# Bidirectional selective state-space block with top-two expert layer over sixteen sequences

A Trainium2 kernel in raw Bass, and a series of changes to it. Each change is traced through the code, then its result is given.

The kernel walks over 16 sequences, and each sequence has a forward and a backward unit of 16 steps (`STEPS`), four state quarters times four channel blocks. In a step, Pool's `times_b` forms the input term in `h`, ScalarE's `decays` prepares `decay` and `copy_bc` fills `b_all` and `c_all`, VectorE's `scan` runs the recurrence and multiplies by `c_all`, and TensorE's `sum_states` adds the states into `y_ps`. The preparation of the following units (projections, convolution, softplus into `dt` and `u`) and the closing work of the previous sequence are threaded into the same steps, while the first turn also builds the expert matrices in `v_ps`. `h`, `decay`, `b_all`, `bc_ps` and `scaled_row` rotate over four or two slots. Order, also between dependent instructions of one engine, rests mostly on counting semaphores, most of whose thresholds are computed from the sequence, the unit `un` or the step.

## The inputs

The reference program's inputs, by name, type and shape:

~~~text
L0_attn_img_patches: float32 [16, 256, 256]
L0_attn_w_in: float32 [256, 256]
L0_attn_b_in: float32 [256]
L0_attn_fm_in_w: float32 [1024, 256]
L0_attn_fm_conv_w: float32 [512, 4]
L0_attn_fm_conv_b: float32 [512]
L0_attn_fm_xproj_w: float32 [160, 512]
L0_attn_fm_dt_w: float32 [512, 128]
L0_attn_fm_dt_b: float32 [512]
L0_attn_fm_A_log: float32 [512, 16]
L0_attn_fm_D: float32 [512]
L0_attn_fm_out_w: float32 [256, 512]
L0_attn_bm_in_w: float32 [1024, 256]
L0_attn_bm_conv_w: float32 [512, 4]
L0_attn_bm_conv_b: float32 [512]
L0_attn_bm_xproj_w: float32 [160, 512]
L0_attn_bm_dt_w: float32 [512, 128]
L0_attn_bm_dt_b: float32 [512]
L0_attn_bm_A_log: float32 [512, 16]
L0_attn_bm_D: float32 [512]
L0_attn_bm_out_w: float32 [256, 512]
L0_attn_ln_g: float32 [256]
L0_attn_ln_b: float32 [256]
L0_attn_w_out: float32 [256, 256]
L0_attn_b_out: float32 [256]
L0_ffn_gate_w: float32 [8, 256]
L0_ffn_W: float32 [256, 256]
L0_ffn_atoms: float32 [64, 2048]
L0_ffn_expert_atom_weights: float32 [8, 64]
L0_ffn_importance: float32 [8, 2048]
L0_ffn_mask_idx: int32 [2048]
L0_c: float32 [16, 256]
L0_wmod: float32 [256, 1536]
~~~

## The kernel

This version passes the check below. Parts that the changes do not touch are left out, as marked.

~~~python
from contextlib import ExitStack
import concourse.bass as bass
from concourse import mybir
F32 = mybir.dt.float32
BF16 = mybir.dt.bfloat16
I32 = mybir.dt.int32
ALU = mybir.AluOpType
ACT = mybir.ActivationFunctionType
AX_X = mybir.AxisListType.X
P = 128
N_SEQ, T, D = 16, 256, 256
DI, DS, TAPS, DTR = 512, 16, 4, 128
FB = D // P
JB = DI // P
TT = T // P
SQ = 4
NQ = DS // SQ
STEPS = NQ * JB
E, A, NS = 8, 64, 2048
NCH = NS // P
EPS = 1e-5
SP = 5
LN_MARGIN = 2.0 ** -29
FWD, BWD = 0, 1
SMALL = 32 * 3
CW, CB, DB, DD, AL, PER_DIR = 0, 16, 20, 24, 28, 28 + JB * DS
BI = 2 * PER_DIR
LG, LB, GW = BI + FB, BI + 2 * FB, BI + 3 * FB
N_SMALL = GW + FB * E
SA, CA, GA, SB_, CB_, GB = range(6)
def build(nc, x, smalls, w_in, in_w, xproj, dt_w, out_w, w_out, w_ffn, b_out, eaw, atoms, imp, idx, c_in, wmod, out):
    rows_dram = nc.dram_tensor("mod_rows_scratch", [N_SEQ, 2, D], F32).ap()
    cols_dram = nc.dram_tensor("mod_cols_scratch", [N_SEQ, P, 12], F32).ap()
    x_seq = x.rearrange("b (t p) f -> b p t f", p=P)
    out_seq = out.rearrange("b (t p) f -> b p t f", p=P)
    with ExitStack() as ctx:
        def sb(name, shape, dt=F32):
            return ctx.enter_context(nc.sbuf_tensor(name, shape, dt))
        def ps(name, shape):
            return ctx.enter_context(nc.psum_tensor(name, shape, F32))
        def sem(name):
            return ctx.enter_context(nc.semaphore(name))
# ... lines 43 to 108 left out
        def late_view(i):
            return late[:, i, :].rearrange("p (t f) -> p t f", f=D)
# ... lines 111 to 146 left out
        conv_step = sem("conv_step")
        xi_ready = sem("xi_ready")
        bc_split = sem("bc_split")
        sp_made = sem("sp_made")
        sp_step = sem("sp_step")
        dt_ready = sem("dt_ready")
        u_ready = sem("u_ready")
        bc_made = sem("bc_made")
        bc_copied = sem("bc_copied")
        exp_done = sem("exp_done")
        w_done = sem("w_done")
        scan_done = sem("scan_done")
        decay_reset = sem("decay_reset")
        p_done = sem("p_done")
        sum_done = sem("sum_done")
        y_done = sem("y_done")
        r_made = sem("r_made")
        r_stats = sem("r_stats")
        r_pow = sem("r_pow")
        r_normed = sem("r_normed")
        r_turned = sem("r_turned")
        r_scaled = sem("r_scaled")
        attn_made = sem("attn_made")
        x1_step = sem("x1_step")
        lg_made = sem("lg_made")
# ... lines 172 to 183 left out
        block = ctx.enter_context(nc.Block())
        def at_least(eng, s, value):
            if not isinstance(value, int) or value > 0:
                eng.wait_ge(s, value)
        def scan_order(ap, d):
            flat = ap.rearrange("p s t -> p (s t)")
            return flat if d == FWD else flat[:, ::-1]
        TURN_USE, IN_USE = 0, 1
        X_USE, Z_USE, XP_USE, DT_USE = (2, 9), (4, 11), (6, 13), (7, 14)
        def a_use(m, use):
            return 16 * m + use
        def a_bank(use):
            return a_ps[:, use % 2, :].rearrange("p (a t) -> p a t", t=T)
        def col(d, at, n=1):
            return small[:, d * PER_DIR + at:d * PER_DIR + at + n]
        N_W = 14
        LOADED = 16 * N_W
# ... lines 201 to 207 left out
            def load_x(m):
                at_least(sp, x_normed, m)
                sp.dma_start(x_in[:], x_seq[bass.ds(m, 1)].rearrange("o p t f -> (o p) t f")).then_inc(x_loaded, 16)
            def load_mod(m):
                at_least(sp, a_read, 16 * (m - 1) + 1)
                sp.dma_start(mod_p[:], cols_dram[bass.ds(m, 1)].rearrange("o p c -> (o p) c")).then_inc(mod_p_loaded, 16)
# ... lines 214 to 221 left out
            def store(m):
                at_least(sp, fin_step, 2 * (m + 1))
                sp.dma_start(out_seq[bass.ds(m, 1)].rearrange("o p t f -> (o p) t f"), acc).then_inc(stored, 16)
# ... lines 225 to 249 left out
        def _(pool):
# ... lines 251 to 259 left out
            pool.affine_select(out=ident[:], in_=ident[:], compare_op=ALU.not_equal, fill=1.0, base=0,
                               pattern=[[-1, P]], channel_multiplier=1)
            for part in range(3):
                if part:
                    pool.wait_ge(pool_init, 2 + part)
                pool.affine_select(out=sel[:], in_=sel[:], compare_op=ALU.not_equal, fill=1.0, base=-32 * part,
                                   pattern=[[-1, 32], [0, P]], channel_multiplier=1).then_inc(pool_init, 1)
            pool.wait_ge(pool_init, 5)
            for e in range(E):
                last = pool.memset(rank[:, :, e:e + 1], float(E - e))
            last.then_inc(consts_ready, 1)
            def norm_pow(m):
                pool.wait_ge(x_stats, 3 * m + 2)
                at_least(pool, x_normed, m)
                pool.tensor_tensor(x_rstd[:], x_var[:], minus_half[:], ALU.pow).then_inc(x_pow, 1)
            def softplus(m, d, part):
                un = 2 * m + d
                if part == 1:
                    pool.wait_ge(sp_step, SP * un + 1)
                    pool.tensor_tensor(u[d][:], sp_e[:], u[d][:], ALU.subtract).then_inc(sp_step, 1)
                elif part == 2:
                    pool.wait_ge(sp_step, SP * un + 5)
                    pool.tensor_tensor(dt[d][:], u[d][:], dt[d][:], ALU.add).then_inc(dt_ready, 1)
                else:
                    pool.wait_ge(dt_ready, un + 1)
                    pool.wait_ge(xi_ready, un + 1)
                    pool.tensor_tensor(u[d][:], dt[d][:], xi[d][:], ALU.mult).then_inc(u_ready, 1)
            def times_b(n, d, k):
                un, q, j = 2 * n + d, k // JB, k % JB
                s = STEPS * un + k
                if k == 0:
                    pool.wait_ge(u_ready, un + 1)
                    if isinstance(n, int) and n == 0 and d == 0:
                        pool.wait_ge(pe_init, 4)
                if j == 0:
                    pool.wait_ge(bc_copied, 4 * (NQ * un + q) + 2)
                at_least(pool, sum_done, s - 3)
                pool.tensor_tensor(h[:, k % 4], u[d][:, j:j + 1, :].broadcast_to([P, SQ, T]), b_all[:, q % 2],
                                   ALU.mult).then_inc(w_done, 1)
            def finish_pow(m, which):
                pool.wait_ge(r_stats, 6 * m + 3 * which + 2)
                pool.tensor_tensor(r_rstd[:], r_var[:], minus_half[:], ALU.pow).then_inc(r_pow, 1)
            def last_sums(m, part):
                if part == 0:
                    pool.wait_ge(ffn_read, 10 * (m + 1))
                    pool.tensor_tensor(acc, acc, gates_bc[:, 1:2, :].broadcast_to([P, TT, D]), ALU.mult)\
                        .then_inc(fin_step, 1)
                else:
                    pool.wait_ge(fin_step, 2 * m + 1)
                    pool.tensor_tensor(acc, acc, x1, ALU.add).then_inc(fin_step, 1)
            def turn(n, more, before):
                for d in (FWD, BWD):
                    for k in range(STEPS):
                        times_b(n, d, k)
                        if 11 <= k < 14 and (d == FWD or more):
                            softplus(n + d, 1 - d, k - 10)
                        if d == FWD and more and k == 4:
                            norm_pow(n + 1)
                        if d == FWD and before and k in (6, 13):
                            finish_pow(n - 1, int(k == 13))
                        if d == BWD and before and k == 15:
                            last_sums(n - 1, 0)
                            last_sums(n - 1, 1)
            norm_pow(0)
            for part in range(1, 4):
                softplus(0, FWD, part)
            turn(0, True, False)
            with pool.Fori(1, N_SEQ - 1) as n:
                turn(n, True, True)
            turn(N_SEQ - 1, False, True)
            finish_pow(N_SEQ - 1, 0)
            finish_pow(N_SEQ - 1, 1)
            last_sums(N_SEQ - 1, 0)
            last_sums(N_SEQ - 1, 1)
        @block.scalar
        def _(act):
            act.wait_ge(w_loaded, LOADED)
# ... lines 337 to 344 left out
            def normalise_x(m):
                act.wait_ge(x_stats, 3 * m + 3)
                act.wait_ge(x_loaded, 16 * (m + 1))
                for t in range(TT):
                    last = act.activation(x_norm[:, t, :], x_in[:, t, :], ACT.Identity,
                                          bias=x_off[:, t:t + 1], scale=x_rstd[:, t:t + 1])
                last.then_inc(x_normed, 1)
# ... lines 352 to 359 left out
            def keep_h0(m):
                at_least(act, r_made, m)
                act.activation(h0_keep[:], h0_t[:], ACT.Copy).then_inc(kept, 1)
            def gelu(m):
                at_least(act, kept, m)
                act.wait_ge(a_made, 16 * m + 2)
                for f in range(FB):
                    last = act.activation(h0_t[:, f, :], a_bank(IN_USE)[:, f, :], ACT.Gelu,
                                          bias=small[:, BI + f:BI + f + 1])
                last.then_inc(a_read, 1)
# ... lines 370 to 377 left out
            def silu_z(m, d, c):
                un = 2 * m + d
                act.wait_ge(a_made, a_use(m, Z_USE[d]) + c + 1)
                if c == 0:
                    at_least(act, y_done, un - 1)
                act.activation(z[d][:, 2 * c:2 * c + 2, :], a_bank(Z_USE[d] + c), ACT.Silu).then_inc(a_read, 1)
            def silu_xi(m, d):
                act.wait_ge(conv_step, TAPS * (2 * m + d + 1))
                act.activation(xi[d][:], xi[d][:], ACT.Silu).then_inc(xi_ready, 1)
            def copy_xproj(m, d):
                un = 2 * m + d
                bank = a_ps[:, XP_USE[d] % 2, :]
                act.wait_ge(a_made, a_use(m, XP_USE[d]) + 1)
                at_least(act, bc_split, 2 * un)
                at_least(act, bc_made, STEPS * (un - 1))
                act.activation(bc_raw[:], bank[0:SMALL, T:2 * T], ACT.Copy)
                act.activation(bc[d][:], bank[0:SMALL, T:2 * T], ACT.Copy)
                act.activation(dtr_t[:], bank[:, 0:T], ACT.Copy).then_inc(a_read, 1)
            def take_dt(m, d, c):
                un = 2 * m + d
                bank = a_bank(DT_USE[d] + c)
                act.wait_ge(a_made, a_use(m, DT_USE[d]) + c + 1)
                if c == 0:
                    at_least(act, u_ready, un - 1)
                    at_least(act, sp_step, SP * un)
                for jj in range(2):
                    j = 2 * c + jj
                    act.activation(dt[d][:, j, :], bank[:, jj, :], ACT.Relu, bias=col(d, DB + j))
                    last = act.activation(sp_e[:, j, :], bank[:, jj, :], ACT.Abs, bias=col(d, DB + j))
                last.then_inc(a_read, 1)
            def exp_ln(m, d):
                act.wait_ge(a_read, a_use(m, DT_USE[d]) + 2)
                act.activation(sp_e[:], sp_e[:], ACT.Exp, scale=-1.0).then_inc(sp_made, 1)
                act.wait_ge(sp_made, 2 * (2 * m + d) + 1)
                act.activation(sp_l[:], sp_e[:], ACT.Ln, bias=1.0).then_inc(sp_made, 1)
            def copy_bc(n, d, q, r):
                g = NQ * (2 * n + d) + q
                act.wait_ge(bc_made, 4 * g + r + 1)
                if r == 0:
                    at_least(act, w_done, JB * (g - 1))
                if r == 2:
                    at_least(act, p_done, JB * (g - 1))
                dst = (b_all if r < 2 else c_all)[:, q % 2, 2 * (r % 2):2 * (r % 2) + 2, :]
                act.activation(dst, bc_ps[:, r % 2, :].rearrange("p (a t) -> p a t", t=T), ACT.Copy)\
                    .then_inc(bc_copied, 1)
            def decays(n, d, k):
                un, q, j = 2 * n + d, k // JB, k % JB
                s = STEPS * un + k
                if k == 0:
                    act.wait_ge(dt_ready, un + 1)
# ... lines 428 to 435 left out
            def normalise(m, which):
                act.wait_ge(r_stats, 6 * m + 3 * which + 3)
                for t in range(TT):
                    src = v_ps[:, 0, t * D:(t + 1) * D] if which == 0 else x1[:, t, :]
                    last = act.activation(r_norm[:, t, :], src, ACT.Identity,
                                          bias=r_off[:, t:t + 1], scale=r_rstd[:, t:t + 1])
                last.then_inc(r_normed, 1)
# ... lines 443 to 456 left out
            def gap(m):
                act.wait_ge(gate_step, 12 * m + 8)
                act.activation(soft[:, 1, :], soft[:, 0, :], ACT.Exp).then_inc(gap_made, 1)
            def copy_expert(e):
# ... lines 461 to 463 left out
                act.activation(experts[:, :, e * D:(e + 1) * D],
                               v_ps[:, e % 2, :].rearrange("p (f r) -> p f r", r=D), ACT.Copy)\
                    .then_inc(v_free if e == E - 1 else expert_read, 1)
            def turn(n, more, before):
                first_turn = isinstance(n, int) and n == 0
                for d in (FWD, BWD):
                    unit_follows = d == FWD or more
                    for k in range(STEPS):
                        decays(n, d, k)
                        q, r = (k // JB, 2 + k % JB) if k % JB < 2 else (k // JB + 1, k % JB - 2)
                        if q < NQ:
                            copy_bc(n, d, q, r)
                        elif unit_follows:
                            copy_bc(n + d, 1 - d, 0, r)
                        if unit_follows:
                            m, o = n + d, 1 - d
                            if k == 2:
                                silu_xi(m, o)
                            if k == 3:
                                silu_z(m, o, 0)
                                silu_z(m, o, 1)
                            if k == 5:
                                copy_xproj(m, o)
                            if k in (7, 8):
                                take_dt(m, o, k - 7)
                            if k == 9:
                                exp_ln(m, o)
                        if more and k in (12, 13):
                            copy_xi(n + 1, d, k - 12)
                        if d == FWD:
                            if more and k == 6:
                                normalise_x(n + 1)
                            if more and k == 9:
                                modulate(n + 1)
                            if k == 10:
                                keep_h0(n)
                            if more and k == 10:
                                gelu(n + 1)
                            if before and k == 8:
                                normalise(n - 1, 0)
                            if before and k == 11:
                                affine(n - 1, 0)
                            if before and k == 15:
                                normalise(n - 1, 1)
                        elif before:
                            if k == 2:
                                affine(n - 1, 1)
                            if k == 5:
                                gap(n - 1)
                        if first_turn and STEPS * d + k >= 6 and k % 4 == 2:
                            copy_expert(4 * d + k // 4 - 1)
                if first_turn:
                    copy_expert(E - 1)
# ... lines 517 to 543 left out
        def _(pe):
# ... lines 545 to 568 left out
            def turn_x(m):
                pe.wait_ge(x_normed, m + 1)
                at_least(pe, a_read, 16 * m - 1)
                if isinstance(m, int) and m == 0:
                    pe.wait_ge(dve_init, 8)
                for t in range(TT):
                    for f in range(FB):
                        last = pe.transpose(a_ps[:, 0, f * T + t * P:f * T + (t + 1) * P],
                                            x_norm[:, t, f * P:(f + 1) * P], ident[:])
                last.then_inc(a_made, 1)
            def input_projection(m):
                pe.wait_ge(a_read, 16 * m + 1)
                for o in range(FB):
                    for f in range(FB):
                        last = pe.matmul(a_ps[:, 1, o * T:(o + 1) * T], w_in_sb[:, f, o * P:(o + 1) * P],
                                         h_t[:, f, :], start=(f == 0), stop=(f == FB - 1))
                last.then_inc(a_made, 1)
            def inner(m, d, which, c):
                use = (X_USE, Z_USE)[which][d] + c
                pe.wait_ge(a_read, max(a_use(0, use) - 1, IN_USE + 1) + 16 * m)
                for jj in range(2):
                    o = which * DI + (2 * c + jj) * P
                    for f in range(FB):
                        last = pe.matmul(a_ps[:, use % 2, jj * T:(jj + 1) * T], in_w_sb[:, d, f, o:o + P],
                                         h0_t[:, f, :], start=(f == 0), stop=(f == FB - 1))
                last.then_inc(a_made, 1)
# ... lines 595 to 603 left out
            def dt_projection(m, d, c):
# ... lines 605 to 610 left out
                last.then_inc(a_made, 1)
            def spread(n, d, q, r):
                un = 2 * n + d
                g = NQ * un + q
                if q == 0 and r == 0:
                    pe.wait_ge(bc_split, 2 * (un + 1))
                at_least(pe, bc_copied, 4 * g + r - 1)
                for i in range(2):
                    row = (0 if r < 2 else DS) + SQ * q + 2 * (r % 2) + i
                    last = pe.matmul(bc_ps[:, r % 2, i * T:(i + 1) * T], sel[:, row, :], bc[d][:],
                                     start=True, stop=True)
                last.then_inc(bc_made, 1)
            def sum_states(n, d, k):
                un, q, j = 2 * n + d, k // JB, k % JB
                s = STEPS * un + k
                pe.wait_ge(p_done, s + 1)
                if k == 0:
                    at_least(pe, y_done, un)
                if q == 0:
                    if isinstance(n, int) and un == 0 and k == 0:
                        pe.wait_ge(diag_ready, 1)
                    pe.matmul(y_ps[:, j, :], diag_d[:, d, j, :], xi[d][:, j, :], start=(j % 2 == 0), stop=False,
                              skip_group_check=True)
                for i in range(SQ):
                    last = pe.matmul(y_ps[:, j, :], ident[:], h[:, k % 4, i, :], start=False,
                                     stop=(q == NQ - 1 and i == SQ - 1), skip_group_check=True)
                last.then_inc(sum_done, 1)
# ... lines 638 to 668 left out
            def logits(m):
                pe.wait_ge(r_scaled, 2 * m + 2)
                for t in range(TT):
                    for f in range(FB):
                        last = pe.matmul(v_ps[:, 1, t * E:(t + 1) * E], h2_t[:, f, t * P:(t + 1) * P],
                                         small[:, GW + f * E:GW + (f + 1) * E], start=(f == 0), stop=(f == FB - 1))
                last.then_inc(lg_made, 1)
            def ffn(m, c):
                t, part = c // 5, c % 5
                width = 2 * D if part < 4 else D
                if c == 1:
                    pe.wait_ge(gate_step, 12 * m + 1)
                if c >= 2:
                    pe.wait_ge(ffn_read, 10 * m + c - 1)
                for f in range(FB):
                    last = pe.matmul(v_ps[:, c % 2, 0:width], h2_t[:, f, t * P:(t + 1) * P],
                                     experts[:, f, 2 * D * part:2 * D * part + width],
                                     start=(f == 0), stop=(f == FB - 1))
                last.then_inc(ffn_made, 1)
            def expert_chunk(i):
                e, c = i // NCH, i % NCH
                pe.wait_ge(hot_made, i + 1)
                if c == 0 and e >= 2:
                    pe.wait_ge(expert_read, e - 1)
                for f in range(FB):
                    last = pe.matmul(v_ps[:, e % 2, f * D:(f + 1) * D], col_hot[:, c, f * P:(f + 1) * P],
                                     scaled_row[:, i % 4, :], start=(c == 0 and f == 0), stop=(c == NCH - 1),
                                     skip_group_check=True)
                last.then_inc(hot_used, 1)
            def turn(n, more, before):
                first_turn = isinstance(n, int) and n == 0
                for d in (FWD, BWD):
                    unit_follows = d == FWD or more
                    for k in range(STEPS):
                        if first_turn:
                            for i in range(4):
                                expert_chunk(4 * (STEPS * d + k) + i)
                        q, r = (k // JB + 2, 0) if k % JB == 3 else (k // JB + 1, k % JB + 1)
                        if q < NQ:
                            spread(n, d, q, r)
                        elif unit_follows:
                            spread(n + d, 1 - d, q - NQ, r)
                        if unit_follows:
                            m, o = n + d, 1 - d
                            if k in (0, 1):
                                inner(m, o, 1, k)
                            if k == 3:
                                x_projection(m, o)
                            if k in (5, 6):
                                dt_projection(m, o, k - 5)
                        if more and k in (10, 11):
                            inner(n + 1, d, 0, k - 10)
                        if d == FWD:
                            if more and k == 7:
                                turn_x(n + 1)
                            if more and k == 9:
                                input_projection(n + 1)
                            if before:
                                if k in (2, 3):
                                    join(n - 1, k - 2)
                                if k == 8:
                                    turn_r(n - 1, 0)
                                if k == 10:
                                    attention_out(n - 1)
                                if k == 15:
                                    turn_r(n - 1, 1)
                        elif before:
                            if k == 2:
                                logits(n - 1)
                            if 3 <= k < 13:
                                ffn(n - 1, k - 3)
                        sum_states(n, d, k)
            turn_x(0)
            input_projection(0)
            for which in range(2):
                for c in range(2):
                    inner(0, FWD, which, c)
            x_projection(0, FWD)
            for c in range(2):
                dt_projection(0, FWD, c)
            for c in range(2):
                inner(0, BWD, 0, c)
            for r in range(4):
                spread(0, FWD, 0, r)
            spread(0, FWD, 1, 0)
            turn(0, True, False)
            with pe.Fori(1, N_SEQ - 1) as n:
                turn(n, True, True)
            turn(N_SEQ - 1, False, True)
            m = N_SEQ - 1
            join(m, 0)
            join(m, 1)
            turn_r(m, 0)
            attention_out(m)
            turn_r(m, 1)
            logits(m)
            for c in range(10):
                ffn(m, c)
        @block.vector
        def _(dve):
            dve.wait_ge(w_loaded, LOADED)
            dve.tensor_reduce(eaw_s[:, 0:1], eaw_sb[:], AX_X, ALU.max, negate=True).then_inc(dve_init, 1)
            dve.wait_ge(act_init, 2)
            dve.reciprocal(eaw_s[:, 2:3], eaw_s[:, 1:2]).then_inc(dve_init, 1)
            dve.wait_ge(dve_init, 2)
            dve.tensor_scalar(eaw_sb[:], eaw_sb[:], eaw_s[:, 2:3], None, ALU.mult).then_inc(dve_init, 1)
            dve.wait_ge(pe_init, 1)
            dve.tensor_copy(c_t[:], v_ps[:, 0, 0:FB * N_SEQ].rearrange("p (f b) -> p f b", b=N_SEQ))\
# ... lines 777 to 781 left out
            sign = late[0:N_SEQ, 7, :].rearrange("p (g f) -> p g f", f=D)
            dve.tensor_scalar(sign, raw, 0.0, 2.0, ALU.is_ge, ALU.mult).then_inc(dve_start, 1)
            dve.tensor_scalar(mod_rows, raw, -1.0, None, ALU.mult).then_inc(dve_init, 1)
            dve.wait_ge(dve_init, 6)
            dve.tensor_tensor(mod_rows, mod_rows, raw, ALU.max).then_inc(dve_init, 1)
            dve.wait_ge(dve_start, 1)
            dve.tensor_scalar(sign, sign, 1.0, None, ALU.subtract).then_inc(dve_start, 1)
# ... lines 789 to 794 left out
            dve.scalar_tensor_tensor(out=mod_rows, in0=mod_rows, scalar=0.25, in1=sign,
                                     op0=ALU.max, op1=ALU.mult).then_inc(dve_init, 1)
            def chain(ins, count):
                ins.then_inc(dve_start, 1)
                dve.wait_ge(dve_start, count)
            def first_norm(m, part):
                if part == 0:
                    dve.wait_ge(x_loaded, 16 * (m + 1))
# ... lines 803 to 811 left out
                    dve.wait_ge(x_aggr, m + 1)
                    dve.tensor_scalar(x_var[:], x_mv[:, :, 1], EPS, None, ALU.add).then_inc(x_stats, 1)
                else:
                    dve.wait_ge(x_pow, m + 1)
                    dve.scalar_tensor_tensor(out=x_off[:], in0=x_mv[:, :, 0], scalar=-1.0, in1=x_rstd[:],
                                             op0=ALU.mult, op1=ALU.mult).then_inc(x_stats, 1)
            def finish_norm(m, which, part):
                base = 6 * m + 3 * which
                if part == 0:
                    if which == 0:
                        dve.wait_ge(r_made, m + 1)
# ... lines 823 to 829 left out
                    dve.memset(spare[:], 0.0)
                    for t in range(TT):
                        last = dve.bn_aggr(r_mv[:, t, :], r_st[:, t, :])
                    last.then_inc(r_aggr, 1)
                    dve.wait_ge(r_aggr, 2 * m + which + 1)
                    dve.tensor_scalar(r_var[:], r_mv[:, :, 1], EPS, None, ALU.add).then_inc(r_stats, 1)
                else:
                    dve.wait_ge(r_pow, 2 * m + which + 1)
                    dve.scalar_tensor_tensor(out=r_off[:], in0=r_mv[:, :, 0], scalar=-1.0, in1=r_rstd[:],
                                             op0=ALU.mult, op1=ALU.mult).then_inc(r_stats, 1)
            def reset_decay(d, buf):
                first_token = 0 if d == FWD else T - 1
                dve.memset(decay[:, buf, :, first_token:first_token + 1], 0.0).then_inc(decay_reset, 1)
            def scan(n, d, k):
                un, q, j = 2 * n + d, k // JB, k % JB
                s = STEPS * un + k
                dve.wait_ge(exp_done, s + 1)
                dve.wait_ge(w_done, s + 1)
                if k < 2:
                    dve.wait_ge(decay_reset, 2 * un + k + 1)
                row = scan_order(h[:, k % 4], d)
                dve.tensor_tensor_scan(row, scan_order(decay[:, k % 2], d), row, 0.0, ALU.mult, ALU.add)\
                    .then_inc(scan_done, 1)
                if j == 0:
                    dve.wait_ge(bc_copied, 4 * (NQ * un + q) + 4)
                dve.wait_ge(scan_done, s + 1)
                dve.tensor_tensor(h[:, k % 4], h[:, k % 4], c_all[:, q % 2], ALU.mult).then_inc(p_done, 1)
                if k >= STEPS - 2:
                    reset_decay(1 - d, k % 2)
            def conv(m, d, layer):
                un = 2 * m + d
                if layer == 0:
                    dve.wait_ge(a_read, 16 * m + (4 if d == FWD else 11))
                    at_least(dve, sum_done, STEPS * (un - 2) + JB)
                else:
                    dve.wait_ge(conv_step, TAPS * un + layer)
                for j in range(JB):
                    at = layer if d == FWD else TAPS - 1 - layer
                    src = x_pad[d][:, j, at:at + T]
                    w = col(d, CW + TAPS * j + layer)
                    if layer == 0:
                        last = dve.tensor_scalar(xi[d][:, j, :], src, w, col(d, CB + j), ALU.mult, ALU.add)
                    else:
                        last = dve.scalar_tensor_tensor(out=xi[d][:, j, :], in0=src, scalar=w,
                                                         in1=xi[d][:, j, :], op0=ALU.mult, op1=ALU.add)
                last.then_inc(conv_step, 1)
            def rounded(m, d):
                un = 2 * m + d
                dve.wait_ge(sp_made, 2 * un + 1)
                at_least(dve, w_done, STEPS * (un - 1))
                dve.tensor_scalar(u[d][:], sp_e[:], 1.0, 1.0, ALU.add, ALU.subtract).then_inc(sp_step, 1)
            def log1p(m, d):
                un = 2 * m + d
                dve.wait_ge(sp_step, SP * un + 2)
                dve.wait_ge(sp_made, 2 * un + 2)
                dve.scalar_tensor_tensor(out=u[d][:], in0=sp_l[:], scalar=-LN_MARGIN, in1=u[d][:],
                                         op0=ALU.add, op1=ALU.add).then_inc(sp_step, 1)
                dve.scalar_tensor_tensor(out=sp_e[:], in0=sp_e[:], scalar=-2.0, in1=sp_e[:],
                                         op0=ALU.add, op1=ALU.mult).then_inc(sp_step, 1)
                dve.wait_ge(sp_step, SP * un + 4)
                dve.scalar_tensor_tensor(out=u[d][:], in0=sp_e[:], scalar=-0.5, in1=u[d][:],
                                         op0=ALU.mult, op1=ALU.max).then_inc(sp_step, 1)
            def split_bc(m, d):
                un = 2 * m + d
                q1, q2 = slice(32, 64), slice(64, 96)
                dve.wait_ge(a_read, 16 * m + (7 if d == FWD else 14))
                dve.tensor_tensor(bc_rest[q2, :], bc_raw[q2, :], bc[d][q2, :], ALU.subtract)
                dve.tensor_tensor(bc_mid[q2, :], bc_raw[q2, :], bc[d][q2, :], ALU.subtract)
                dve.tensor_tensor(bc[d][q1, :], bc_raw[q1, :], bc[d][q1, :], ALU.subtract).then_inc(bc_split, 1)
                dve.wait_ge(bc_split, 2 * un + 1)
                dve.tensor_tensor(bc[d][q2, :], bc_rest[q2, :], bc_mid[q2, :], ALU.subtract).then_inc(bc_split, 1)
            def gate_y(n, d):
                un = 2 * n + d
                dve.wait_ge(sum_done, STEPS * (un + 1))
                at_least(dve, r_made, n)
                if isinstance(n, int) and n == 0:
                    dve.wait_ge(mod_stored, 32)
                dve.tensor_tensor(y_t[d][:], y_ps[:], z[d][:], ALU.mult).then_inc(y_done, 1)
            def residual(m):
                dve.wait_ge(attn_made, m + 1)
                dve.wait_ge(res_loaded, 48 * (m + 1))
                dve.tensor_tensor(x1, v_ps[:, 0, :].rearrange("p (t f) -> p t f", f=D),
                                  gates_bc[:, 0:1, :].broadcast_to([P, TT, D]), ALU.mult).then_inc(x1_step, 1)
                dve.wait_ge(x1_step, 2 * m + 1)
                dve.tensor_tensor(x1, x1, x_res, ALU.add).then_inc(x1_step, 1)
            def gates(m, part):
                base = 12 * m
                done = [0]
                def step(ins):
                    done[0] += 1
                    ins.then_inc(gate_step, 1)
                    dve.wait_ge(gate_step, base + done[0])
                def best(src, v, which):
# ... lines 923 to 925 left out
                    step(dve.tensor_tensor(hot[:, which], hot[:, which], rank[:], ALU.mult))
                    dve.tensor_reduce(top[:, 2 + v, :], hot[:, which], AX_X, ALU.max).then_inc(gate_aux, 1)
                    dve.wait_ge(gate_aux, 2 * m + which + 1)
                    return rank[:], top[:, 2 + v, :, None].broadcast_to(wide)
                if part == 0:
# ... lines 931 to 936 left out
                    dve.scalar_tensor_tensor(out=lg2[:], in0=hot[:, 0], scalar=-1000.0, in1=lg[:],
                                             op0=ALU.mult, op1=ALU.add).then_inc(gate_aux2, 1)
                    dve.wait_ge(gate_aux2, 4 * m + 2)
                    a, b = best(lg2[:], 1, 1)
                    dve.tensor_tensor(hot[:, 1], a, b, ALU.is_equal)
                    step(dve.tensor_tensor(soft[:, 0, :], top[:, 1, :], top[:, 0, :], ALU.subtract))
                else:
# ... lines 944 to 952 left out
                    dve.wait_ge(gate_aux2, 4 * m + 3)
                    dve.tensor_tensor(gate[:], hot[:, 0], hot[:, 1], ALU.add).then_inc(gate_aux2, 1)
                    dve.wait_ge(gate_aux2, 4 * m + 4)
                    step(dve.tensor_copy(soft[:, 2, :], soft[:, 0, :]))
            def weigh(m, c):
# ... lines 958 to 961 left out
                if part == 4:
                    dve.tensor_tensor(acc[:, t, :], v_ps[:, c % 2, 0:D], acc[:, t, :], ALU.add).then_inc(ffn_read, 1)
                    if t == TT - 1:
                        dve.wait_ge(ffn_read, 10 * (m + 1))
                        dve.sem_inc(v_free, 1)
                    return
                e = 2 * part
                src, g = v_ps[:, c % 2, 0:D], gate[:, t, e:e + 1]
                if part == 0:
                    dve.tensor_scalar(acc[:, t, :], src, g, None, ALU.mult).then_inc(acc_step, 1)
                else:
                    dve.scalar_tensor_tensor(out=acc[:, t, :], in0=src, scalar=g, in1=acc[:, t, :],
                                             op0=ALU.mult, op1=ALU.add).then_inc(acc_step, 1)
                dve.wait_ge(acc_step, 8 * m + 4 * t + part + 1)
                dve.scalar_tensor_tensor(out=acc[:, t, :], in0=v_ps[:, c % 2, D:2 * D], scalar=gate[:, t, e + 1:e + 2],
                                         in1=acc[:, t, :], op0=ALU.mult, op1=ALU.add).then_inc(ffn_read, 1)
            def scaled_rows(i):
                e, c = i // NCH, i % NCH
                if i >= 4:
                    dve.wait_ge(hot_used, i - 3)
                dve.tensor_scalar(scaled_row[:, i % 4, :], iota_f[:], rc_f[:, 0, c:c + 1],
                                  weighted[:, c, e:e + 1], ALU.is_equal, ALU.mult).then_inc(hot_made, 1)
            reset_decay(FWD, 0)
            reset_decay(FWD, 1)
            first_norm(0, 0)
            first_norm(0, 1)
            for layer in range(TAPS):
                conv(0, FWD, layer)
            split_bc(0, FWD)
            rounded(0, FWD)
            log1p(0, FWD)
            for layer in range(TAPS):
                conv(0, BWD, layer)
            dve.wait_ge(consts_ready, 1)
            dve.wait_ge(act_init, 5)
            for d in (FWD, BWD):
                dve.tensor_scalar(neg_a[:, d], neg_a[:, d], -1.0, None, ALU.mult)
                for j in range(JB):
                    last = dve.tensor_scalar(diag_d[:, d, j, :], ident[:], col(d, DD + j), None, ALU.mult)
            last.then_inc(diag_ready, 1)
            chain(dve.tensor_scalar(weighted[:], weighted[:], 1.0, None, ALU.add), 4)
            chain(dve.reciprocal(weighted[:], weighted[:]), 5)
            dve.wait_ge(pe_init, 4)
            chain(dve.tensor_tensor(weighted[:], v_ps[:, 1, 0:NCH * E].rearrange("p (c e) -> p c e", e=E),
                                    weighted[:], ALU.mult), 6)
            dve.tensor_single_scalar(rc_i[:, 0, :], idx_i[:], D.bit_length() - 1, ALU.arith_shift_right)
            chain(dve.tensor_single_scalar(rc_i[:, 1, :], idx_i[:], D - 1, ALU.bitwise_and), 7)
# ... lines 1009 to 1013 left out
            def turn(n, more, before):
                first_turn = isinstance(n, int) and n == 0
                for d in (FWD, BWD):
                    for k in range(STEPS):
                        scan(n, d, k)
                        if k == 0 and d == FWD and not first_turn:
                            gate_y(n - 1, BWD)
                        if k == 0 and d == BWD:
                            gate_y(n, FWD)
                        if k == 5 and (d == FWD or more):
                            split_bc(n + d, 1 - d)
                        if k == 8 and (d == FWD or more):
                            rounded(n + d, 1 - d)
                        if k == 11 and (d == FWD or more):
                            log1p(n + d, 1 - d)
                        if k >= STEPS - TAPS and more:
                            conv(n + 1, d, k - (STEPS - TAPS))
                        if d == FWD:
                            if more and k == 1:
                                first_norm(n + 1, 0)
                            if more and k == 3:
                                first_norm(n + 1, 1)
                            if before:
                                if k == 4:
                                    finish_norm(n - 1, 0, 0)
                                if k == 6:
                                    finish_norm(n - 1, 0, 1)
                                if k == 11:
                                    residual(n - 1)
                                    finish_norm(n - 1, 1, 0)
                                if k == 13:
                                    finish_norm(n - 1, 1, 1)
                        elif before:
                            if k == 2:
                                gates(n - 1, 0)
                            if k == 4:
                                gates(n - 1, 1)
                            if 5 <= k < 15:
                                weigh(n - 1, k - 5)
                        if first_turn:
                            for i in range(4):
                                scaled_rows(4 * (STEPS * d + k) + i)
# ... lines 1056 to 1070 left out
def kernel(**inputs):
# ... lines 1072 to 1075 left out
    def blocks(w):
        return np.ascontiguousarray(w.reshape(-1, P, w.shape[-1]).transpose(1, 0, 2))
    def both(name):
        return [a[f"attn_{p}_{name}"] for p in ("fm", "bm")]
    def flat(w):
        return blocks(w).reshape(P, -1)
# ... lines 1082 to 1109 left out
    for name, value in arrays.items():
        value = np.ascontiguousarray(value)
        fed[f"{name}_dram"] = value
        args.append(nc.dram_tensor(f"{name}_dram", value.shape, mybir.dt.from_np(value.dtype), kind="ExternalInput").ap())
    out = nc.dram_tensor("out_dram", [N_SEQ, T, D], F32, kind="ExternalOutput").ap()
# ... lines 1115 to 1118 left out
~~~

## The check

Each version is built for the chip and then run in the instruction-level simulator with its race detector on. The run must end, and the outputs must be finite and agree with the reference within bounds. A version can fail by a data race (a PSUM bank conflict among them), a semaphore race, a deadlock, NaN or inf, wrong values, a read of memory that it has not written, or a refusal by the build. The simulator fills memory that was never written with NaN and refuses most reads of bytes that still belong to an earlier tile.

## Change 1, to the kernel above

~~~diff
--- before.py
+++ after.py
@@ -321,7 +321,7 @@
                             last_sums(n - 1, 0)
                             last_sums(n - 1, 1)
             norm_pow(0)
-            for part in range(1, 4):
+            for part in range(1, 5):
                 softplus(0, FWD, part)
             turn(0, True, False)
             with pool.Fori(1, N_SEQ - 1) as n:
~~~

The Pool prologue now runs softplus for parts 1 to 4 of unit 0 instead of parts 1 to 3, with softplus itself and the loop in turn as before. Two things are to be checked: whether u_ready rises exactly once for each unit that times_b and take_dt count on it, and whether every write of u[FWD] is ordered before the reads in times_b.

`softplus` tests for part 1 and part 2 and sends everything else to its `else` branch, so part 3 and part 4 both multiply `dt[d]` by `xi[d]` into `u[d]` and end in `.then_inc(u_ready, 1)`. The prologue therefore raises `u_ready` to 2 for unit 0 alone. `times_b(0, BWD, 0)` waits for `un + 1`, which is 2, and that value now stands before unit 1 has a product. Count and unit no longer agree.

The second multiply waits for `dt_ready` 1 and `xi_ready` 1. Part 2 raises the former and `silu_xi` the latter, and both already held when part 3 began, so neither tells that part 3's multiply has ended. Two writes of the whole of `u[FWD]` stand on Pool with no wait for the first between them, ahead of `times_b(0, FWD, 0)`, which count 1 releases.

The Trainium skill, in "GPSIMD Engine Reference", says that consecutive Pool instructions are no barrier between the Q7 cores. Each core here rewrites its own partitions with equal products, so a chip would keep the bytes; the race detector still refuses the second write.

Verdict: it fails with a data race.

Result: the version failed with a data race.

~~~text
RaceCondition: Single-core race (core 0)
WRITE(u0) without proper synchronization with prior op WRITE(u0) which is Pool instruction #28, but this WRITE is only synchronized with Pool instructions through #27.
Prior Instruction I-190 :  PL TensorTensor wait:S[xi_ready]>=1 out=[dt.float32@u0_set:[[1024, 128], [1, 1024]]] in=[dt.float32@dt0_set:[[1024, 128], [1, 1024]], dt.float32@xi0_set:[[1024, 128], [1, 1024]]] op=AluOpType.mult  update:S[u_ready]++1
Current Instruction I-193 :  PL TensorTensor wait:S[xi_ready]>=1 out=[dt.float32@u0_set:[[1024, 128], [1, 1024]]] in=[dt.float32@dt0_set:[[1024, 128], [1, 1024]], dt.float32@xi0_set:[[1024, 128], [1, 1024]]] op=AluOpType.mult  update:S[u_ready]++1
~~~

## Change 2, to the kernel above

~~~diff
--- before.py
+++ after.py
@@ -19,8 +19,6 @@
 E, A, NS = 8, 64, 2048
 NCH = NS // P
 EPS = 1e-5
-SP = 5
-LN_MARGIN = 2.0 ** -29
 FWD, BWD = 0, 1
 SMALL = 32 * 3
 CW, CB, DB, DD, AL, PER_DIR = 0, 16, 20, 24, 28, 28 + JB * DS
@@ -156,7 +154,6 @@
         exp_done = sem("exp_done")
         w_done = sem("w_done")
         scan_done = sem("scan_done")
-        decay_reset = sem("decay_reset")
         p_done = sem("p_done")
         sum_done = sem("sum_done")
         y_done = sem("y_done")
@@ -275,10 +272,14 @@
             def softplus(m, d, part):
                 un = 2 * m + d
                 if part == 1:
-                    pool.wait_ge(sp_step, SP * un + 1)
+                    pool.wait_ge(sp_step, 3 * un + 1)
                     pool.tensor_tensor(u[d][:], sp_e[:], u[d][:], ALU.subtract).then_inc(sp_step, 1)
                 elif part == 2:
-                    pool.wait_ge(sp_step, SP * un + 5)
+                    pool.wait_ge(sp_step, 3 * un + 2)
+                    pool.wait_ge(sp_made, 2 * un + 2)
+                    pool.tensor_tensor(u[d][:], u[d][:], sp_l[:], ALU.add).then_inc(sp_step, 1)
+                elif part == 3:
+                    pool.wait_ge(sp_step, 3 * un + 3)
                     pool.tensor_tensor(dt[d][:], u[d][:], dt[d][:], ALU.add).then_inc(dt_ready, 1)
                 else:
                     pool.wait_ge(dt_ready, un + 1)
@@ -311,7 +312,7 @@
                 for d in (FWD, BWD):
                     for k in range(STEPS):
                         times_b(n, d, k)
-                        if 11 <= k < 14 and (d == FWD or more):
+                        if 11 <= k < 15 and (d == FWD or more):
                             softplus(n + d, 1 - d, k - 10)
                         if d == FWD and more and k == 4:
                             norm_pow(n + 1)
@@ -321,7 +322,7 @@
                             last_sums(n - 1, 0)
                             last_sums(n - 1, 1)
             norm_pow(0)
-            for part in range(1, 4):
+            for part in range(1, 5):
                 softplus(0, FWD, part)
             turn(0, True, False)
             with pool.Fori(1, N_SEQ - 1) as n:
@@ -399,7 +400,7 @@
                 act.wait_ge(a_made, a_use(m, DT_USE[d]) + c + 1)
                 if c == 0:
                     at_least(act, u_ready, un - 1)
-                    at_least(act, sp_step, SP * un)
+                    at_least(act, sp_step, 3 * un)
                 for jj in range(2):
                     j = 2 * c + jj
                     act.activation(dt[d][:, j, :], bank[:, jj, :], ACT.Relu, bias=col(d, DB + j))
@@ -700,9 +701,6 @@
                 for d in (FWD, BWD):
                     unit_follows = d == FWD or more
                     for k in range(STEPS):
-                        if first_turn:
-                            for i in range(4):
-                                expert_chunk(4 * (STEPS * d + k) + i)
                         q, r = (k // JB + 2, 0) if k % JB == 3 else (k // JB + 1, k % JB + 1)
                         if q < NQ:
                             spread(n, d, q, r)
@@ -737,6 +735,9 @@
                                 logits(n - 1)
                             if 3 <= k < 13:
                                 ffn(n - 1, k - 3)
+                        if first_turn:
+                            for i in range(4):
+                                expert_chunk(4 * (STEPS * d + k) + i)
                         sum_states(n, d, k)
             turn_x(0)
             input_projection(0)
@@ -839,23 +840,21 @@
                                              op0=ALU.mult, op1=ALU.mult).then_inc(r_stats, 1)
             def reset_decay(d, buf):
                 first_token = 0 if d == FWD else T - 1
-                dve.memset(decay[:, buf, :, first_token:first_token + 1], 0.0).then_inc(decay_reset, 1)
+                return dve.memset(decay[:, buf, :, first_token:first_token + 1], 0.0)
             def scan(n, d, k):
                 un, q, j = 2 * n + d, k // JB, k % JB
                 s = STEPS * un + k
                 dve.wait_ge(exp_done, s + 1)
                 dve.wait_ge(w_done, s + 1)
-                if k < 2:
-                    dve.wait_ge(decay_reset, 2 * un + k + 1)
                 row = scan_order(h[:, k % 4], d)
                 dve.tensor_tensor_scan(row, scan_order(decay[:, k % 2], d), row, 0.0, ALU.mult, ALU.add)\
                     .then_inc(scan_done, 1)
+                if k >= STEPS - 2:
+                    reset_decay(1 - d, k % 2)
                 if j == 0:
                     dve.wait_ge(bc_copied, 4 * (NQ * un + q) + 4)
                 dve.wait_ge(scan_done, s + 1)
                 dve.tensor_tensor(h[:, k % 4], h[:, k % 4], c_all[:, q % 2], ALU.mult).then_inc(p_done, 1)
-                if k >= STEPS - 2:
-                    reset_decay(1 - d, k % 2)
             def conv(m, d, layer):
                 un = 2 * m + d
                 if layer == 0:
@@ -878,17 +877,6 @@
                 dve.wait_ge(sp_made, 2 * un + 1)
                 at_least(dve, w_done, STEPS * (un - 1))
                 dve.tensor_scalar(u[d][:], sp_e[:], 1.0, 1.0, ALU.add, ALU.subtract).then_inc(sp_step, 1)
-            def log1p(m, d):
-                un = 2 * m + d
-                dve.wait_ge(sp_step, SP * un + 2)
-                dve.wait_ge(sp_made, 2 * un + 2)
-                dve.scalar_tensor_tensor(out=u[d][:], in0=sp_l[:], scalar=-LN_MARGIN, in1=u[d][:],
-                                         op0=ALU.add, op1=ALU.add).then_inc(sp_step, 1)
-                dve.scalar_tensor_tensor(out=sp_e[:], in0=sp_e[:], scalar=-2.0, in1=sp_e[:],
-                                         op0=ALU.add, op1=ALU.mult).then_inc(sp_step, 1)
-                dve.wait_ge(sp_step, SP * un + 4)
-                dve.scalar_tensor_tensor(out=u[d][:], in0=sp_e[:], scalar=-0.5, in1=u[d][:],
-                                         op0=ALU.mult, op1=ALU.max).then_inc(sp_step, 1)
             def split_bc(m, d):
                 un = 2 * m + d
                 q1, q2 = slice(32, 64), slice(64, 96)
@@ -989,7 +977,6 @@
                 conv(0, FWD, layer)
             split_bc(0, FWD)
             rounded(0, FWD)
-            log1p(0, FWD)
             for layer in range(TAPS):
                 conv(0, BWD, layer)
             dve.wait_ge(consts_ready, 1)
@@ -1024,8 +1011,6 @@
                             split_bc(n + d, 1 - d)
                         if k == 8 and (d == FWD or more):
                             rounded(n + d, 1 - d)
-                        if k == 11 and (d == FWD or more):
-                            log1p(n + d, 1 - d)
                         if k >= STEPS - TAPS and more:
                             conv(n + 1, d, k - (STEPS - TAPS))
                         if d == FWD:
~~~

The log1p steps on VectorE give way to a fourth softplus part on Pool that adds sp_l, expert_chunk moves to just before sum_states, and reset_decay loses decay_reset and follows the scan directly. Two things are to be checked: whether each memset of decay is ordered after the scan before it and before the scan that reads it, and whether sp_step rises three times per unit.

`reset_decay` is called when `k >= STEPS - 2`, at steps 14 and 15. In the first pass `scan(0, FWD, 14)` reads all of `decay[:, 0]`, and the next VectorE instruction is now the memset of token 255 in that buffer. The line that awaits this scan, `dve.wait_ge(scan_done, s + 1)` with value 15, stands below the memset. The waits above the scan, `exp_done` 15 and `w_done` 15, are met before it begins and cannot tell its end.

The Trainium skill, in "VectorE: DVE Perf Modes", calls the pause between two VectorE instructions a start-to-start gap and no data-visibility fence. The memset's write is thus unordered against the scan's read. The later reader, `scan(0, BWD, 0)`, stands behind scan 15 and its wait for `scan_done` 16, so the near side decides.

`rounded` brings `sp_step` to `3 * un + 1`, part 1 adds one and part 2 adds one. Part 3 waits for `3 * un + 3` and `take_dt` for `3 * un`, so that place holds. The version ends in a data race on `decay` at step 14.

Verdict: it fails with a data race.

Result: the version failed with a data race.

~~~text
RaceCondition: Single-core race (core 0)
WRITE(decay) without proper synchronization with prior op READ(decay) which is DVE instruction #197, but this WRITE is only synchronized with DVE instructions through #187.
Prior Instruction I-4272 : DVE TensorScalarPtr wait:S[w_done]>=15 out=[dt.float32@h_set+2048:[[4096, 128], [1, 1024]]] in=[dt.float32@decay_set:[[2048, 128], [1, 1024]], 0, dt.float32@h_set+2048:[[4096, 128], [1, 1024]]] op0=AluOpType.mult reverse0=False op1=AluOpType.add reverse1=False apply_transpose=False is_tensor_scalar_addr=False is_scalar_tensor_tensor=True is_tensor_tensor_scan=True negate_second_output=False  update:S[scan_done]++1
Current Instruction I-4273 : DVE Memset out=[dt.float32@decay_set+255:[[2048, 128], [256, 4]]] mode=Const constant=0 
~~~

## Change 3, to the kernel above

~~~diff
--- before.py
+++ after.py
@@ -311,7 +311,7 @@
                 for d in (FWD, BWD):
                     for k in range(STEPS):
                         times_b(n, d, k)
-                        if 11 <= k < 14 and (d == FWD or more):
+                        if 11 <= k < 15 and (d == FWD or more):
                             softplus(n + d, 1 - d, k - 10)
                         if d == FWD and more and k == 4:
                             norm_pow(n + 1)
~~~

Inside turn on Pool, softplus is now called at four steps, k from 11 to 14, for each following unit, while softplus and the prologue loop keep their text. Two things are to be checked: whether u_ready still equals the number of units whose product in u is finished, and whether take_dt cannot overwrite dt[d] while a multiply in softplus may still read it.

In `turn`, step 13 calls part 3 and step 14 calls part 4, and both fall into the `else` branch that writes `u[d]` and raises `u_ready`. The prologue gives 1 for unit 0, and unit 1 then raises the count to 2 and to 3. `times_b(1, FWD, 0)` waits for 3, which unit 1's second product supplies before unit 2 has any, so the count no longer names finished units.

`take_dt` for unit 3 waits for `u_ready` 2, met by unit 1's first multiply, and for `sp_step` 15. That 15 includes unit 2's subtract, which Pool issues behind both multiplies of unit 1, and each Q7 core finishes its share of one instruction before the next. `dt[BWD]` is safe.

What decides is `u[BWD]` itself. Ahead of the second multiply, `times_b(0, FWD, 14)` waits for `sum_done` 11, and the multiply waits for `dt_ready` 2 and `xi_ready` 2. All three can hold before step 13's multiply has ended. The two writes are unordered: a data race, though a chip's cores would store equal values twice.

Verdict: it fails with a data race.

Result: the version failed with a data race.

~~~text
RaceCondition: Single-core race (core 0)
WRITE(u1) without proper synchronization with prior op WRITE(u1) which is Pool instruction #46, but this WRITE is only synchronized with Pool instructions through #44.
Prior Instruction I-230 :  PL TensorTensor wait:S[xi_ready]>=2 out=[dt.float32@u1_set:[[1024, 128], [1, 1024]]] in=[dt.float32@dt1_set:[[1024, 128], [1, 1024]], dt.float32@xi1_set:[[1024, 128], [1, 1024]]] op=AluOpType.mult  update:S[u_ready]++1
Current Instruction I-235 :  PL TensorTensor wait:S[xi_ready]>=2 out=[dt.float32@u1_set:[[1024, 128], [1, 1024]]] in=[dt.float32@dt1_set:[[1024, 128], [1, 1024]], dt.float32@xi1_set:[[1024, 128], [1, 1024]]] op=AluOpType.mult  update:S[u_ready]++1
~~~

## Change 4, to the kernel above

~~~diff
--- before.py
+++ after.py
@@ -275,10 +275,14 @@
             def softplus(m, d, part):
                 un = 2 * m + d
                 if part == 1:
-                    pool.wait_ge(sp_step, SP * un + 1)
+                    pool.wait_ge(sp_step, 3 * un + 1)
                     pool.tensor_tensor(u[d][:], sp_e[:], u[d][:], ALU.subtract).then_inc(sp_step, 1)
                 elif part == 2:
-                    pool.wait_ge(sp_step, SP * un + 5)
+                    pool.wait_ge(sp_step, 3 * un + 2)
+                    pool.wait_ge(sp_made, 2 * un + 2)
+                    pool.tensor_tensor(u[d][:], u[d][:], sp_l[:], ALU.add).then_inc(sp_step, 1)
+                elif part == 3:
+                    pool.wait_ge(sp_step, 3 * un + 3)
                     pool.tensor_tensor(dt[d][:], u[d][:], dt[d][:], ALU.add).then_inc(dt_ready, 1)
                 else:
                     pool.wait_ge(dt_ready, un + 1)
~~~

In softplus, the sp_step thresholds become multiples of three, part 2 now adds sp_l into u, part 3 forms dt, and the multiply by xi falls to later parts; callers and log1p stay. Two things are to be checked: whether some call raises u_ready for each unit before times_b waits on it, and whether the writes of u[d] by log1p and softplus are ordered.

The callers pass parts 1, 2 and 3 only: `range(1, 4)` in the prologue and `k - 10` for `11 <= k < 14`. Part 3 now forms `dt[d]`, and only the `else` branch, left for a part 4, holds `.then_inc(u_ready, 1)`. `u_ready` stays 0 while `times_b(0, FWD, 0)` waits for 1, so Pool would stop there for ever.

For unit 0, `rounded` brings `sp_step` to 1 and part 1 brings it to 2. Part 2 on Pool then waits for `sp_step` 2 and `sp_made` 2, and reads and writes `u[FWD]` to add `sp_l`. `log1p` on VectorE waits for `SP * un + 2`, also 2, and for `sp_made` 2, and its first instruction reads and writes the same `u[FWD]` with the same `sp_l`. One pair of counts releases both, and neither awaits the other's rise.

VectorE's read of `u[FWD]` is therefore unordered against Pool's write. It needs no `u_ready`, so this data race is met in the prologue, before the starved wait can stall the engines; `u` may also take `sp_l` twice.

Verdict: it fails with a data race.

Result: the version failed with a data race.

~~~text
RaceCondition: Single-core race (core 0)
READ(u0) without proper synchronization with prior op WRITE(u0) which is Pool instruction #27, but this READ is only synchronized with Pool instructions through #26.
Prior Instruction I-188 :  PL TensorTensor wait:S[sp_made]>=2 out=[dt.float32@u0_set:[[1024, 128], [1, 1024]]] in=[dt.float32@u0_set:[[1024, 128], [1, 1024]], dt.float32@sp_l_set:[[1024, 128], [1, 1024]]] op=AluOpType.add  update:S[sp_step]++1
[cut]
~~~

## Change 5, to the kernel above

~~~diff
--- before.py
+++ after.py
@@ -19,8 +19,6 @@
 E, A, NS = 8, 64, 2048
 NCH = NS // P
 EPS = 1e-5
-SP = 5
-LN_MARGIN = 2.0 ** -29
 FWD, BWD = 0, 1
 SMALL = 32 * 3
 CW, CB, DB, DD, AL, PER_DIR = 0, 16, 20, 24, 28, 28 + JB * DS
@@ -275,10 +273,14 @@
             def softplus(m, d, part):
                 un = 2 * m + d
                 if part == 1:
-                    pool.wait_ge(sp_step, SP * un + 1)
+                    pool.wait_ge(sp_step, 3 * un + 1)
                     pool.tensor_tensor(u[d][:], sp_e[:], u[d][:], ALU.subtract).then_inc(sp_step, 1)
                 elif part == 2:
-                    pool.wait_ge(sp_step, SP * un + 5)
+                    pool.wait_ge(sp_step, 3 * un + 2)
+                    pool.wait_ge(sp_made, 2 * un + 2)
+                    pool.tensor_tensor(u[d][:], u[d][:], sp_l[:], ALU.add).then_inc(sp_step, 1)
+                elif part == 3:
+                    pool.wait_ge(sp_step, 3 * un + 3)
                     pool.tensor_tensor(dt[d][:], u[d][:], dt[d][:], ALU.add).then_inc(dt_ready, 1)
                 else:
                     pool.wait_ge(dt_ready, un + 1)
@@ -311,7 +313,7 @@
                 for d in (FWD, BWD):
                     for k in range(STEPS):
                         times_b(n, d, k)
-                        if 11 <= k < 14 and (d == FWD or more):
+                        if 11 <= k < 15 and (d == FWD or more):
                             softplus(n + d, 1 - d, k - 10)
                         if d == FWD and more and k == 4:
                             norm_pow(n + 1)
@@ -321,7 +323,7 @@
                             last_sums(n - 1, 0)
                             last_sums(n - 1, 1)
             norm_pow(0)
-            for part in range(1, 4):
+            for part in range(1, 5):
                 softplus(0, FWD, part)
             turn(0, True, False)
             with pool.Fori(1, N_SEQ - 1) as n:
@@ -399,7 +401,7 @@
                 act.wait_ge(a_made, a_use(m, DT_USE[d]) + c + 1)
                 if c == 0:
                     at_least(act, u_ready, un - 1)
-                    at_least(act, sp_step, SP * un)
+                    at_least(act, sp_step, 3 * un)
                 for jj in range(2):
                     j = 2 * c + jj
                     act.activation(dt[d][:, j, :], bank[:, jj, :], ACT.Relu, bias=col(d, DB + j))
@@ -737,6 +739,9 @@
                                 logits(n - 1)
                             if 3 <= k < 13:
                                 ffn(n - 1, k - 3)
+                        if first_turn:
+                            for i in range(4):
+                                expert_chunk(4 * (STEPS * d + k) + i)
                         sum_states(n, d, k)
             turn_x(0)
             input_projection(0)
@@ -878,17 +883,6 @@
                 dve.wait_ge(sp_made, 2 * un + 1)
                 at_least(dve, w_done, STEPS * (un - 1))
                 dve.tensor_scalar(u[d][:], sp_e[:], 1.0, 1.0, ALU.add, ALU.subtract).then_inc(sp_step, 1)
-            def log1p(m, d):
-                un = 2 * m + d
-                dve.wait_ge(sp_step, SP * un + 2)
-                dve.wait_ge(sp_made, 2 * un + 2)
-                dve.scalar_tensor_tensor(out=u[d][:], in0=sp_l[:], scalar=-LN_MARGIN, in1=u[d][:],
-                                         op0=ALU.add, op1=ALU.add).then_inc(sp_step, 1)
-                dve.scalar_tensor_tensor(out=sp_e[:], in0=sp_e[:], scalar=-2.0, in1=sp_e[:],
-                                         op0=ALU.add, op1=ALU.mult).then_inc(sp_step, 1)
-                dve.wait_ge(sp_step, SP * un + 4)
-                dve.scalar_tensor_tensor(out=u[d][:], in0=sp_e[:], scalar=-0.5, in1=u[d][:],
-                                         op0=ALU.mult, op1=ALU.max).then_inc(sp_step, 1)
             def split_bc(m, d):
                 un = 2 * m + d
                 q1, q2 = slice(32, 64), slice(64, 96)
@@ -989,7 +983,6 @@
                 conv(0, FWD, layer)
             split_bc(0, FWD)
             rounded(0, FWD)
-            log1p(0, FWD)
             for layer in range(TAPS):
                 conv(0, BWD, layer)
             dve.wait_ge(consts_ready, 1)
@@ -1024,8 +1017,6 @@
                             split_bc(n + d, 1 - d)
                         if k == 8 and (d == FWD or more):
                             rounded(n + d, 1 - d)
-                        if k == 11 and (d == FWD or more):
-                            log1p(n + d, 1 - d)
                         if k >= STEPS - TAPS and more:
                             conv(n + 1, d, k - (STEPS - TAPS))
                         if d == FWD:
~~~

The log1p steps on VectorE are replaced by a fourth softplus part on Pool with three sp_step counts per unit, and a loop of expert_chunk calls is added before sum_states in the first turn. Two things are to be checked: whether sp_step reaches every new threshold only after the step it stands for, and whether each chunk enters v_ps and hot_used exactly once.

`rounded` waits for `sp_made` `2 * un + 1` and brings `sp_step` to `3 * un + 1`. Part 1 waits for that and adds one, part 2 waits for `3 * un + 2` and adds one, and part 3 waits for `3 * un + 3`. `take_dt` waits for `3 * un` before the unit's `exp_ln`, so no rise comes early, and this place holds.

The loop at the top of the TensorE step is still there, so every chunk is issued twice, and each issue ends in `last.then_inc(hot_used, 1)`. In step 0 the queue holds chunks 0 to 3, then `spread` and `inner`, then chunks 0 to 3 again. In step 1, `scaled_rows(4)` waits for `hot_used` `i - 3`, which is 1, and overwrites `scaled_row[:, 0]`. Count 1 comes from chunk 0's first issue, while its second issue, further down the queue, reads that slot too.

VectorE's write is unordered against that TensorE read, a data race. Chunks 4 to 15 also enter `v_ps` twice with `start` false, but wrong experts would show only in the outputs, long after step 1.

Verdict: it fails with a data race.

Result: the version failed with a data race.

~~~text
RaceCondition: Single-core race (core 0)
WRITE(scaled_row) without proper synchronization with prior op READ(scaled_row) which is PE instruction #117, but this WRITE is only synchronized with PE instructions through #103.
Prior Instruction I-2120 :  PE Matmult out=[dt.float32@v_ps_set+256:[[1024, 128], [1, 256]]] in=[dt.float32@scaled_row_set:[[1024, 128], [1, 256]], dt.float32@late_set+128:[[4096, 128], [1, 128]]] start_tensor_calc=False stop_tensor_calc=False tile_size=(128, 128) tile_position=(0, 0)  update:S[hot_used]++1
[cut]
~~~
